# A change to a kernel

A Trainium2 kernel in raw Bass. Each change is traced through the code before it is run; then its result is given, and at the end why.

## The inputs

From the reference program:

~~~python
kernel_name = 'mk_lm_tower_d2_tok_ids512_r4_ae2697'
~~~

The reference program's inputs, by name, type and shape:

~~~text
x: int32 [1, 2048]
L0_tok_w: float32 [50257, 128]
L0_attn_w_qkv: float32 [128, 384]
L0_attn_w_proj: float32 [128, 128]
L0_ffn_gate_w: float32 [64, 128]
L0_ffn_w1: float32 [64, 128, 128]
L0_ffn_w3: float32 [64, 128, 128]
L0_ffn_w2: float32 [64, 128, 128]
L0_ffn_sw1: float32 [128, 352]
L0_ffn_sw3: float32 [128, 352]
L0_ffn_sw2: float32 [352, 128]
L1_attn_pe: float32 [2, 512, 128]
L1_attn_conv_w: float32 [128, 128, 3]
L1_attn_conv_b: float32 [128]
L1_attn_in_proj_w: float32 [384, 128]
L1_attn_in_proj_b: float32 [384]
L1_attn_out_proj_w: float32 [128, 128]
L1_attn_out_proj_b: float32 [128]
L1_attn_ln1_g: float32 [128]
L1_attn_ln1_b: float32 [128]
L1_attn_w1: float32 [256, 128]
L1_attn_b1: float32 [256]
L1_attn_w2: float32 [128, 256]
L1_attn_b2: float32 [128]
L1_attn_ln2_g: float32 [128]
L1_attn_ln2_b: float32 [128]
L1_ffn_router_w: float32 [128, 4]
L1_ffn_router_b: float32 [4]
L1_ffn_enc_w1: float32 [4, 128, 256]
L1_ffn_enc_b1: float32 [4, 256]
L1_ffn_enc_w2: float32 [4, 256, 256]
L1_ffn_enc_b2: float32 [4, 256]
L1_ffn_enc_g: float32 [4, 256]
L1_ffn_enc_beta: float32 [4, 256]
L1_ffn_attn_in_w: float32 [4, 256, 768]
L1_ffn_attn_in_b: float32 [4, 768]
L1_ffn_attn_out_w: float32 [4, 256, 256]
L1_ffn_attn_out_b: float32 [4, 256]
L1_ffn_lstm_wi_f: float32 [4, 256, 1024]
L1_ffn_lstm_wh_f: float32 [4, 256, 1024]
L1_ffn_lstm_b_f: float32 [4, 1024]
L1_ffn_lstm_wi_b: float32 [4, 256, 1024]
L1_ffn_lstm_wh_b: float32 [4, 256, 1024]
L1_ffn_lstm_b_b: float32 [4, 1024]
L1_ffn_sig_w1: float32 [4, 512, 256]
L1_ffn_sig_b1: float32 [4, 256]
L1_ffn_sig_w2: float32 [4, 256, 256]
L1_ffn_sig_b2: float32 [4, 256]
L1_ffn_tan_w1: float32 [4, 512, 256]
L1_ffn_tan_b1: float32 [4, 256]
L1_ffn_tan_w2: float32 [4, 256, 256]
L1_ffn_tan_b2: float32 [4, 256]
L1_ffn_dec_w1: float32 [4, 256, 256]
L1_ffn_dec_b1: float32 [4, 256]
L1_ffn_dec_w2: float32 [4, 256, 128]
L1_ffn_dec_b2: float32 [4, 128]
L1_ffn_dec_g: float32 [4, 128]
L1_ffn_dec_beta: float32 [4, 128]
~~~

## The kernel

This version passes the check below. Parts that the changes do not touch are left out, as marked.

~~~python
import numpy as np
from contextlib import ExitStack
import concourse.bass as bass
from concourse import mybir
# ... lines 5 to 10 stand in the diff
P = 128
T = 2048
D = 128
TILES = T // P
BLK = 512
BLKS = T // BLK
EPS = 1e-5
NEG = -1e30
HEADS = 8
HD = D // HEADS
class Core:
    def __init__(self, nc, ctx):
        self.nc = nc
        self.loaded = nc.alloc_semaphore("loaded")
        self.loaded_odd = nc.alloc_semaphore("loaded_odd")
        self.stored = nc.alloc_semaphore("stored")
        self.multiplied = nc.alloc_semaphore("multiplied")
        self.evacuated = nc.alloc_semaphore("evacuated")
        self.activated = nc.alloc_semaphore("activated")
        self.stepped = nc.alloc_semaphore("stepped")
        self.vectored = nc.alloc_semaphore("vectored")
        self.transposed = nc.alloc_semaphore("transposed")
        self.copied = nc.alloc_semaphore("copied")
        self.pooled = nc.alloc_semaphore("pooled")
        self.gathered = nc.alloc_semaphore("gathered")
        self.first, self.last = self.loaded.num, self.pooled.num
        self.count = 0
        self.psum = ctx.enter_context(nc.psum_tensor("banks", [P, 8, BLK], F32))
        self.ident = ctx.enter_context(nc.sbuf_tensor("ident", [P, P], F32))
# ... lines 40 to 42 left out
    def sb(self, mem, name, shape, dtype=F32):
        self.count += 1
        return mem.enter_context(self.nc.sbuf_tensor(f"{name}_{self.count}", shape, dtype))
    def clear(self):
        with self.nc.Block() as block:
            @block.vector
            def _(dve):
                dve.sem_clear(range(self.first, self.last + 1))
class Chain:
    def __init__(self, eng, sem):
        self.eng, self.sem, self.n = eng, sem, 0
    def __call__(self, ins):
        self.n += 1
        ins.then_inc(self.sem, 1)
        self.eng.wait_ge(self.sem, self.n)
def constants(c):
    nc = c.nc
    with nc.Block() as block:
        @block.gpsimd
        def _(pool):
            step = Chain(pool, c.pooled)
            step(nc.gpsimd.memset(c.ident[:, :], 0.0))
            step(nc.gpsimd.affine_select(out=c.ident[:, :], in_=c.ident[:, :], compare_op=ALU.not_equal,
                                         fill=1.0, base=0, pattern=[[-1, P]], channel_multiplier=1))
            step(nc.gpsimd.memset(c.identb[:, :], 0.0))
            step(nc.gpsimd.affine_select(out=c.identb[:, :], in_=c.identb[:, :], compare_op=ALU.not_equal,
                                         fill=1.0, base=0, pattern=[[-1, P]], channel_multiplier=1))
            step(nc.gpsimd.memset(c.headmask[:, :], 1.0))
            step(nc.gpsimd.affine_select(out=c.headmask[:, :], in_=c.headmask[:, :], compare_op=ALU.is_ge,
                                         fill=0.0, base=0, pattern=[[-HD, HEADS]], channel_multiplier=1))
            step(nc.gpsimd.affine_select(out=c.headmask[:, :], in_=c.headmask[:, :], compare_op=ALU.is_ge,
                                         fill=0.0, base=HD - 1, pattern=[[HD, HEADS]], channel_multiplier=-1))
# ... lines 75 to 79 left out
        def _(pool):
            nc.gpsimd.dma_start(idx[:, :], ids).then_inc(c.gathered, 16)
            pool.wait_ge(c.gathered, 16)
            for i in range(TILES):
                nc.gpsimd.indirect_dma_start(
                    out=c.x[:, i, :], out_offset=None, in_=table,
                    in_offset=bass.IndirectOffsetOnAxis(ap=idx[:, i:i + 1], axis=0),
                ).then_inc(c.gathered, 16)
            pool.wait_ge(c.gathered, 16 * (TILES + 1))
def normalize(c, src, dst, n, width, gamma=None, beta=None, loads=(), plus=None, residual=None):
    nc = c.nc
    with ExitStack() as mem:
# ... lines 92 to 95 left out
        block = mem.enter_context(nc.Block())
# ... lines 97 to 101 left out
        def _(sp):
            for to, frm in loads:
                sp.dma_start(to, frm).then_inc(c.loaded, 16)
            if loads:
                sp.wait_ge(c.loaded, 16 * len(loads))
        @block.vector
        def _(dve):
# ... lines 109 to 118 left out
            nc.vector.tensor_scalar(var[:, :], var[:, :], 1.0 / width, EPS, ALU.mult, ALU.add).then_inc(c.vectored, 1)
# ... lines 120 to 128 left out
        def _(act):
            act.wait_ge(c.vectored, 1)
            nc.scalar.activation(std[:, :], var[:, :], ACT.Sqrt).then_inc(c.activated, 1)
    c.clear()
def transpose_tiles(c, tiles):
    nc = c.nc
    with nc.Block() as block:
        @block.tensor
        def _(pe):
            for j, (sources, _) in enumerate(tiles):
                if j >= 8:
                    pe.wait_ge(c.evacuated, j - 7)
                for q, source in enumerate(sources):
                    last = nc.tensor.transpose(c.psum[:, j % 8, q * P:(q + 1) * P], source, c.ident[:, :])
                last.then_inc(c.transposed, 1)
        @block.scalar
        def _(act):
            for j, (sources, target) in enumerate(tiles):
                act.wait_ge(c.transposed, j + 1)
                nc.scalar.activation(target, c.psum[:, j % 8, :len(sources) * P], ACT.Copy).then_inc(c.evacuated, 1)
    c.clear()
def dense_features(c, xT, w, kt, mt, out, func, bias=None, loads=(), m_size=P):
    nc = c.nc
    jobs = [(m, b) for m in range(mt) for b in range(BLKS)]
    with nc.Block() as block:
        @block.sync
        def _(sp):
            for to, frm in loads:
                sp.dma_start(to, frm).then_inc(c.loaded, 16)
        @block.tensor
        def _(pe):
            if loads:
                pe.wait_ge(c.loaded, 16 * len(loads))
            for j, (m, b) in enumerate(jobs):
                if j >= 8:
                    pe.wait_ge(c.evacuated, j - 7)
                for k in range(kt):
                    last = nc.tensor.matmul(c.psum[0:m_size, j % 8, :], w(k, m), xT(k, b),
# ... lines 167 to 180 left out
def dense_tokens(c, xT, w, kt, cols, out, plus=None, loads=(), scale=None):
    nc = c.nc
    jobs = [(i, n) for i in range(TILES) for n in range(len(cols))]
    with nc.Block() as block:
        @block.sync
        def _(sp):
            for to, frm in loads:
                sp.dma_start(to, frm).then_inc(c.loaded, 16)
        @block.tensor
        def _(pe):
            if loads:
                pe.wait_ge(c.loaded, 16 * len(loads))
            for j, (i, n) in enumerate(jobs):
                if j >= 8:
                    pe.wait_ge(c.evacuated, j - 7)
                for k in range(kt):
                    last = nc.tensor.matmul(c.psum[:, j % 8, 0:cols[n]], xT(k, i), w(k, n),
# ... lines 198 to 227 left out
            def _(pool):
                step = Chain(pool, c.pooled)
                step(nc.gpsimd.memset(mask[:, :], 0.0))
                step(nc.gpsimd.affine_select(out=mask[:, :], in_=mask[:, :], compare_op=ALU.is_ge, fill=NEG,
                                             base=0, pattern=[[1, span * P]], channel_multiplier=-1))
                step(nc.gpsimd.affine_select(out=mask[:, :], in_=mask[:, :], compare_op=ALU.is_ge, fill=NEG,
                                             base=2 * w * P, pattern=[[-1, span * P]], channel_multiplier=1))
# ... lines 235 to 306 left out
        def sb(name, shape):
            return c.sb(mem, name, shape)
# ... lines 309 to 330 left out
        def _(dve):
            for h in range(HEADS):
                nc.vector.tensor_scalar(kTm[:, h, :], kT[:, :], c.headmask[:, h:h + 1], None, ALU.mult)
    c.clear()
EXPERTS0, TOPK, SHARED = 64, 8, 352
SHARED_PARTS = [(0, 128), (128, 128), (256, 96)]
def moe(c, gate_wT, w1, w3, w2, sw1, sw3, sw2):
    nc = c.nc
    with ExitStack() as mem:
        def sb(name, shape):
            return c.sb(mem, name, shape)
# ... lines 342 to 357 left out
        with nc.Block() as block:
            @block.vector
            def _(dve):
# ... lines 361 to 363 left out
                for i in range(TILES):
                    dve.wait_ge(c.vectored, i + 1)
                    last = nc.vector.match_replace(rest[:, i, :], best[:, i, :], logits[:, i, :], -3e38)
# ... lines 367 to 377 left out
            def _(act):
                act.wait_ge(c.stepped, 2)
                nc.scalar.activation(gate[:, :, :], gate[:, :, :], ACT.Exp).then_inc(c.activated, 1)
# ... lines 381 to 383 left out
def shared_expert(c, xT, s1, s3, s2):
    nc = c.nc
    parts = len(SHARED_PARTS)
# ... lines 387 to 392 left out
            def _(pe):
                for j, (m, b) in enumerate(jobs):
                    a, n = SHARED_PARTS[m]
                    if j >= 4:
                        pe.wait_ge(c.evacuated, j - 3)
                    nc.tensor.matmul(c.psum[0:n, 2 * (j % 4), :], s1[:, a:a + n], xT[:, b * BLK:(b + 1) * BLK],
                                     start=True, stop=True)
                    nc.tensor.matmul(c.psum[0:n, 2 * (j % 4) + 1, :], s3[:, a:a + n], xT[:, b * BLK:(b + 1) * BLK],
                                     start=True, stop=True).then_inc(c.multiplied, 1)
            @block.scalar
            def _(act):
                for j, (m, b) in enumerate(jobs):
                    n = SHARED_PARTS[m][1]
                    act.wait_ge(c.multiplied, j + 1)
                    if j >= 2:
                        act.wait_ge(c.evacuated, j - 1)
                    nc.scalar.activation(sig[0:n, j % 2, :], c.psum[0:n, 2 * (j % 4), :], ACT.Sigmoid).then_inc(c.activated, 1)
            @block.vector
            def _(dve):
                step = Chain(dve, c.stepped)
                for j, (m, b) in enumerate(jobs):
                    n = SHARED_PARTS[m][1]
                    h = hid[0:n, m, b * BLK:(b + 1) * BLK]
                    dve.wait_ge(c.activated, j + 1)
                    step(nc.vector.tensor_tensor(h, sig[0:n, j % 2, :], c.psum[0:n, 2 * (j % 4), :], ALU.mult))
                    nc.vector.tensor_tensor(h, h, c.psum[0:n, 2 * (j % 4) + 1, :], ALU.mult).then_inc(c.evacuated, 1)
# ... lines 419 to 422 left out
def routed_experts(c, xT, gate, w1, w3, w2):
# ... lines 424 to 426 left out
    with ExitStack() as mem:
# ... lines 428 to 434 left out
            def _(dve):
                dve.sem_inc(hidden, 2)
                dve.sem_inc(output, 6)
                dve.sem_inc(added, 4)
        with nc.Block() as block:
            @block.sync
            def _(sp):
                with sp.Fori(0, PAIRS) as pair:
                    for par in range(2):
                        sp.wait_ge(output, pair * 8 + (4 * par + 2))
                        for j, w in enumerate((w1, w3, w2)):
                            sp.dma_start(wt[:, par, j, :], w[bass.ds(pair * 2 + par, 1), :, :].rearrange("a p n -> p (a n)")
                                         ).then_inc(weights[par], 16)
            @block.tensor
            def _(pe):
# ... lines 450 to 458 left out
                def down(n0, pos):
# ... lines 460 to 462 left out
                    for t in range(4):
                        last = nc.tensor.matmul(c.psum[:, 4 + q, t * D:(t + 1) * D], hid[:, q, t * P:(t + 1) * P],
                                                wt[:, par, 2, :], start=True, stop=True)
                    last.then_inc(output, 1)
# ... lines 467 to 476 left out
            def _(act):
                with act.Fori(0, PAIRS) as pair:
                    for pos in range(8):
                        act.wait_ge(c.multiplied, pair * 8 + (pos + 1))
                        act.wait_ge(hidden, pair * 8 + (pos + 1))
                        nc.scalar.activation(sig[:, pos % 2, :], c.psum[:, 2 * (pos % 2), :], ACT.Sigmoid).then_inc(c.activated, 1)
            @block.vector
            def _(dve):
                def make_hidden(n0, pos):
                    q = pos % 2
                    dve.wait_ge(c.activated, n0 + pos + 1)
                    nc.vector.tensor_tensor(sig[:, q, :], sig[:, q, :], c.psum[:, 2 * q, :], ALU.mult).then_inc(c.stepped, 1)
                    dve.wait_ge(c.stepped, n0 + pos + 1)
                    dve.wait_ge(output, n0 + pos + 5)
                    nc.vector.tensor_tensor(hid[:, q, :], sig[:, q, :], c.psum[:, 2 * q + 1, :], ALU.mult).then_inc(hidden, 1)
                def add(n0, pos, e):
# ... lines 493 to 495 left out
                    for t in range(4):
                        i = 4 * b + t
                        last = nc.vector.scalar_tensor_tensor(
                            out=c.x[:, i, :], in0=c.psum[:, 4 + q, t * D:(t + 1) * D], scalar=gate[:, i, bass.ds(e, 1)],
                            in1=c.x[:, i, :], op0=ALU.mult, op1=ALU.add)
                    last.then_inc(added, 1)
# ... lines 502 to 511 left out
def layer1_attention(c, a):
    nc = c.nc
    with ExitStack() as mem:
        def sb(name, shape):
            return c.sb(mem, name, shape)
# ... lines 517 to 538 left out
            def _(dve):
                nc.vector.memset(xT[:, 0:1], 0.0)
                nc.vector.memset(xT[:, T + 1:T + 2], 0.0)
# ... lines 542 to 559 left out
        with nc.Block() as block:
            @block.vector
            def _(dve):
                nc.vector.tensor_tensor(h[:, :, :], h[:, :, :], out_b[:, :].unsqueeze(1).to_broadcast([P, TILES, D]), ALU.add)
# ... lines 564 to 567 left out
            dense_features(c, lambda k, b: cols(b), lambda k, m: w1[:, m * D:(m + 1) * D], 1, 2,
                           lambda m, b: hid[:, m, b * BLK:(b + 1) * BLK], ACT.Relu, bias=lambda m: b1[:, m:m + 1])
            dense_tokens(c, lambda k, i: hid[:, k, i * P:(i + 1) * P], lambda k, n: w2[:, k, :], 2, [D],
                         lambda i, n: h[:, i, :], plus=lambda i, n: b2[:, :])
        normalize(c, h[:, :, :], h[:, :, :], TILES, D, gamma=ln[:, 2, :], beta=ln[:, 3, :], plus=xn[:, :, :],
                  residual=c.x[:, :, :])
EXPERTS = 4
W = 256
KT = W // P
GROUPS = 4
GH = 4
PARTS = 6
STACK = PARTS * HD
# ... lines 581 to 586 stand in the diff
def expert_front(c, a, e, xT, zx):
    nc = c.nc
    with ExitStack() as mem:
        oT = c.sb(mem, "f_oT", [P, GROUPS, T])
        with ExitStack() as m1:
            qkv = c.sb(m1, "f_qkv", [P, TILES, 3 * W])
            with ExitStack() as m2:
                w1, b1 = c.sb(m2, "f_w1", [P, W]), c.sb(m2, "f_b1", [P, KT])
                w2, rows = c.sb(m2, "f_w2", [P, KT, W]), c.sb(m2, "f_rows", [P, 3, W])
                hid, h = c.sb(m2, "f_hid", [P, KT, T]), c.sb(m2, "f_h", [P, TILES, W])
                loads = [(w1[:, :], a["enc_w1"][e]), (b1[:, :], a["enc_b1"][e]), (w2[:, :, :], a["enc_w2"][e])]
                loads += [(rows[:, j, :], wide(a[n][e])) for j, n in enumerate(("enc_b2", "enc_g", "enc_beta"))]
                dense_features(c, lambda k, b: xT[:, b * BLK:(b + 1) * BLK], lambda k, m: w1[:, m * P:(m + 1) * P], 1, KT,
                               lambda m, b: hid[:, m, b * BLK:(b + 1) * BLK], ACT.Relu, bias=lambda m: b1[:, m:m + 1],
                               loads=loads)
                dense_tokens(c, lambda k, i: hid[:, k, i * P:(i + 1) * P], lambda k, n: w2[:, k, :], KT, [W],
                             lambda i, n: h[:, i, :], plus=lambda i, n: rows[:, 0, :])
                normalize(c, h[:, :, :], h[:, :, :], TILES, W, gamma=rows[:, 1, :], beta=rows[:, 2, :])
                transpose_tiles(c, [([h[:, 4 * b + q, k * P:(k + 1) * P] for q in range(4)], hid[:, k, b * BLK:(b + 1) * BLK])
                                    for k in range(KT) for b in range(BLKS)])
                with ExitStack() as m3:
                    win, bin_ = c.sb(m3, "f_in_w", [P, KT, 3 * W]), c.sb(m3, "f_in_b", [P, 3 * W])
                    at = [(0, BLK), (BLK, 3 * W)]
                    dense_tokens(c, lambda k, i: hid[:, k, i * P:(i + 1) * P], lambda k, n: win[:, k, at[n][0]:at[n][1]],
                                 KT, [y - x for x, y in at], lambda i, n: qkv[:, i, at[n][0]:at[n][1]],
                                 plus=lambda i, n: bin_[:, at[n][0]:at[n][1]],
# ... lines 613 to 615 left out
        wo, bo = c.sb(mem, "f_wo", [P, GROUPS, W]), c.sb(mem, "f_bo", [P, KT])
        with nc.Block() as block:
            @block.vector
            def _(dve):
                nc.vector.memset(wo[:, :, :], 0.0)
# ... lines 621 to 624 left out
        for d, way in enumerate("fb"):
            input_projection(c, hT, a["lstm_wi_" + way][e], a["lstm_b_" + way][e], zx[d], e)
def input_projection(c, hT, wi_dram, b_dram, zx, e):
    nc = c.nc
    with ExitStack() as mem:
        wi, bias = c.sb(mem, "p_wi", [P, KT, GATES]), c.sb(mem, "p_b", [P, GATES])
        stage = c.sb(mem, "p_stage", [P, 4, GATES])
        with nc.Block() as block:
            @block.sync
            def _(sp):
                sp.dma_start(wi[:, :, :], wi_dram).then_inc(c.loaded, 16)
                sp.dma_start(bias[:, :], wide(b_dram)).then_inc(c.loaded, 16)
                for i in range(TILES):
                    sp.wait_ge(c.evacuated, 2 * (i + 1))
                    sp.dma_start(zx[i * P:(i + 1) * P, :, bass.ds(e, 1), :].rearrange("t j c n -> t j (c n)"),
                                 stage[:, i % 4, :].rearrange("p (j n) -> p j n", j=4)).then_inc(c.stored, 16)
                    if i % 4 == 3:
                        sp.wait_ge(c.stored, 16 * (i + 1))
                        sp.sem_inc(c.pooled, 1)
            @block.tensor
            def _(pe):
                pe.wait_ge(c.loaded, 32)
                for j in range(2 * TILES):
# ... lines 648 to 650 left out
                    for k in range(KT):
                        last = nc.tensor.matmul(c.psum[:, j % 8, :], hT[:, k, i * P:(i + 1) * P],
                                                wi[:, k, n * BLK:(n + 1) * BLK], start=(k == 0), stop=(k == KT - 1))
                    last.then_inc(c.multiplied, 1)
            @block.vector
            def _(dve):
                dve.wait_ge(c.loaded, 32)
                for j in range(2 * TILES):
                    i, n = divmod(j, 2)
                    dve.wait_ge(c.multiplied, j + 1)
                    if j % 8 == 0 and j:
                        dve.wait_ge(c.pooled, j // 8)
                    nc.vector.tensor_tensor(stage[:, i % 4, n * BLK:(n + 1) * BLK], c.psum[:, j % 8, :],
                                            bias[:, n * BLK:(n + 1) * BLK], ALU.add).then_inc(c.evacuated, 1)
        c.clear()
def full_attention(c, qkv, oT):
    nc = c.nc
    with ExitStack() as mem:
        qs, ks = c.sb(mem, "g_qs", [P, GH, T], BF16), c.sb(mem, "g_ks", [P, GH, T], BF16)
        v4 = c.sb(mem, "g_v4", [P, TILES, GH, 32])
        sel = c.sb(mem, "g_sel", [P, GH, 32])
        neg = c.sb(mem, "g_neg_max", [P, TILES, GH])
        with nc.Block() as block:
            @block.gpsimd
            def _(pool):
                step = Chain(pool, c.pooled)
                step(nc.gpsimd.memset(sel[:, :, :], 0.0))
                step(nc.gpsimd.affine_select(out=sel[:, :, :], in_=sel[:, :, :], compare_op=ALU.not_equal, fill=1.0,
                                             base=-HD, pattern=[[-32, GH], [0, 32]], channel_multiplier=1))
                step(nc.gpsimd.memset(v4[:, :, :, HD:32], 0.0))
                step(nc.gpsimd.memset(v4[:, :, :, HD:HD + 1], 1.0))
            @block.vector
            def _(dve):
                nc.vector.memset(ks[STACK:STACK + 3, :, :], 1.0)
# ... lines 685 to 690 left out
def split_heads(c, qkv, qs, ks, v4, g):
    nc = c.nc
    with ExitStack() as mem:
# ... lines 694 to 698 left out
        def part(s, n):
# ... lines 700 to 702 left out
        with nc.Block() as block:
            @block.gpsimd
            def _(pool):
                nc.gpsimd.tensor_copy(v4[:, :, :, 0:HD], heads(qkv[:, :, bass.ds(g * (GH * HD) + 2 * W, GH * HD)]))
            @block.scalar
            def _(act):
                for level in range(3):
                    for s in range(2):
                        if level:
                            act.wait_ge(c.vectored, 2 * (level - 1) + s + 1)
# ... lines 713 to 715 left out
                for j, (h, half, s) in enumerate(jobs):
# ... lines 717 to 719 left out
                    nc.scalar.activation(ks[0:STACK, h, half * 1024:(half + 1) * 1024], bf[0:STACK, j % 8, :],
                                         ACT.Copy).then_inc(c.copied, 1)
            @block.vector
            def _(dve):
                done = 0
                for level in range(2):
                    for s in range(2):
# ... lines 727 to 729 left out
                        if level:
                            dve.wait_ge(c.vectored, s + 1)
                        nc.vector.tensor_tensor(heads(rest[s][:, :, :]), src, part(s, places[s][level][0]),
                                                ALU.subtract).then_inc(c.vectored, 1)
                for j, (h, half, s) in enumerate(jobs):
# ... lines 735 to 737 left out
                    nc.vector.tensor_copy(qs[0:STACK, h, half * 1024:(half + 1) * 1024], bf[0:STACK, j % 8, :]).then_inc(c.evacuated, 1)
            @block.tensor
            def _(pe):
                pe.wait_ge(c.activated, 12)
                for j, (h, half, s) in enumerate(jobs):
                    if j >= 8:
                        pe.wait_ge(c.copied if s else c.evacuated, (j - 8) // 2 + 1)
                    for q in range(8):
                        last = nc.tensor.transpose(bf[0:STACK, j % 8, q * P:(q + 1) * P], stacks[s][:, half * 8 + q, h, :],
                                                   c.identb[:, :])
                    last.then_inc(c.transposed, 1)
        c.clear()
def row_maxima(c, qs, ks, neg):
    nc = c.nc
    with ExitStack() as mem:
        parts = c.sb(mem, "r_parts", [P, TILES, GH, 4], BF16)
        rest = c.sb(mem, "r_rest", [P, TILES, GH])
        bf = c.psum[:, :, :].rearrange("p b f -> p (b f)").bitcast(BF16).rearrange("p (b f) -> p b f", b=8)
        with nc.Block() as block:
            @block.tensor
            def _(pe):
                for j in range(GH * TILES):
                    h, i = divmod(j, TILES)
                    if j >= 2:
                        pe.wait_ge(c.vectored, j - 1)
                    for b in range(BLKS):
                        last = nc.tensor.matmul(c.psum[:, 4 * (j % 2) + b, :], qs[0:STACK, h, i * P:(i + 1) * P],
                                                ks[0:STACK, h, b * BLK:(b + 1) * BLK], start=True, stop=True)
                    last.then_inc(c.multiplied, 1)
                pe.wait_ge(c.stepped, 5)
                pe.wait_ge(c.vectored, GH * TILES)
                for j in range(2 * GH):
                    h, half = divmod(j, 2)
                    for q in range(8):
                        last = nc.tensor.transpose(bf[STACK:STACK + 3, j, q * P:(q + 1) * P], parts[:, half * 8 + q, h, 0:3],
                                                   c.identb[:, :])
                    last.then_inc(c.transposed, 1)
            @block.vector
            def _(dve):
                for j in range(GH * TILES):
                    h, i = divmod(j, TILES)
                    dve.wait_ge(c.multiplied, j + 1)
                    nc.vector.tensor_reduce(neg[:, i, h:h + 1], c.psum[:, 4 * (j % 2):4 * (j % 2) + 4, :].rearrange("p b f -> p (b f)"),
                                            AX, ALU.max, negate=True).then_inc(c.vectored, 1)
                dve.wait_ge(c.vectored, GH * TILES)
# ... lines 783 to 789 left out
            def _(act):
                for j in range(2 * GH):
                    h, half = divmod(j, 2)
                    act.wait_ge(c.transposed, j + 1)
                    nc.scalar.activation(qs[STACK:STACK + 3, h, half * 1024:(half + 1) * 1024], bf[STACK:STACK + 3, j, :],
                                         ACT.Copy).then_inc(c.copied, 1)
        c.clear()
def attend(c, qs, ks, v4, sel, oT, g, b):
    nc = c.nc
    jobs, ahead, rows = 2 * TILES, 2, STACK + 3
    with ExitStack() as mem:
        probs = c.sb(mem, "t_probs", [P, 3, 2 * BLK])
        got, inv = c.sb(mem, "t_got", [P, BLK]), c.sb(mem, "t_inv", [P, BLK])
        with nc.Block() as block:
            @block.tensor
            def _(pe):
                def scores(n):
                    if n >= 3:
                        pe.wait_ge(c.activated, n - 2)
                    for two in range(2):
                        h = 2 * (n % 2) + two
                        last = nc.tensor.matmul(c.psum[:, 2 * (n % 3) + two, :], ks[0:rows, h, n // 2 * P:(n // 2 + 1) * P],
                                                qs[0:rows, h, bass.ds(b * BLK, BLK)], start=True, stop=True)
                    last.then_inc(c.multiplied, 1)
                for n in range(ahead):
                    scores(n)
                for n in range(jobs):
# ... lines 817 to 819 left out
                    for two in range(2):
                        h = 2 * (n % 2) + two
                        last = nc.tensor.matmul(c.psum[32 * h:32 * h + 32, 6, :], v4[:, n // 2, h, :],
                                                probs[:, n % 3, two * BLK:(two + 1) * BLK],
                                                start=(n < 2), stop=(n >= jobs - 2))
                    last.then_inc(c.copied, 1)
                pe.wait_ge(c.vectored, 1)
                nc.tensor.matmul(c.psum[:, 7, :], sel[:, :, :].rearrange("p h m -> p (h m)"), got[:, :],
                                 start=True, stop=True).then_inc(c.transposed, 1)
            @block.scalar
            def _(act):
                for n in range(jobs):
                    act.wait_ge(c.multiplied, n + 1)
                    if n >= 3:
                        act.wait_ge(c.copied, n - 2)
                    pair = c.psum[:, 2 * (n % 3):2 * (n % 3) + 2, :].rearrange("p a f -> p (a f)")
                    nc.scalar.activation(probs[:, n % 3, :], pair, ACT.Exp, scale=float(HD) ** -0.5).then_inc(c.activated, 1)
            @block.vector
            def _(dve):
                dve.wait_ge(c.copied, jobs)
                nc.vector.tensor_copy(got[:, :], c.psum[:, 6, :]).then_inc(c.vectored, 1)
                dve.wait_ge(c.transposed, 1)
                nc.vector.reciprocal(inv[:, :], c.psum[:, 7, :]).then_inc(c.vectored, 1)
                dve.wait_ge(c.vectored, 2)
                nc.vector.tensor_tensor(oT[:, bass.ds(g, 1), bass.ds(b * BLK, BLK)].rearrange("p a f -> p (a f)"),
                                        got[:, :], inv[:, :], ALU.mult)
        c.clear()
def lstms(c, a, zx, hist):
# ... lines 848 to 856 stand in the diff
        cell = c.sb(mem, "l_cell", [P, 2, UNITS])
        kept = c.sb(mem, "l_kept", [P, 2, UNITS])
        fresh = c.sb(mem, "l_fresh", [P, 2, UNITS])
        squashed = c.sb(mem, "l_squashed", [P, 2, UNITS])
# ... lines 861 to 898 stand in the diff
                for d in range(2):
                    dve.sem_inc(sems["summed"][d], 2 * CH)
                    dve.sem_inc(sems["kept"][d], 1)
        with nc.Block() as block:
            @block.sync
            def _(sp):
                with sp.Fori(0, steps // (2 * CH)) as pair:
                    for q in range(2):
                        for d in range(2):
                            at = pair * (2 * CH) + q * CH
                            sp.wait_ge(sems["summed"][d], at + CH)
                            first = at if d == 0 else at * (-1) + (steps - CH)
                            for j in range(4):
                                sp.dma_start(xin[32 * j:32 * j + EXPERTS, d, q, :, :],
                                             zx[d][bass.ds(first, CH), j, :, :].rearrange("t c n -> c t n")
# ... lines 914 to 934 stand in the diff
                                                h[:, d, u * 32:(u + 1) * 32],
                                                sel[:, half, :, :, :].rearrange("p k e f -> p (k e f)"), start=True, stop=True)
                    last.then_inc(sems["turned"][d], 1)
                products(0, None, 0)
                products(0, None, 1)
                products(1, None, 0)
                turn(0, 0)
                products(1, None, 1)
                with pe.Fori(1, steps) as s:
                    products(0, s, 0)
                    turn(1, s - 1)
                    products(0, s, 1)
                    products(1, s, 0)
                    turn(0, s)
                    products(1, s, 1)
                turn(1, steps - 1)
# ... lines 951 to 963 stand in the diff
                    return gates[:, d, n * UNITS:(n + 1) * UNITS]
                with dve.Fori(0, steps // (2 * CH)) as pair:
                    for q in range(2):
                        for d in range(2):
                            dve.wait_ge(xin_in[d][q], pair * 64 + 64)
                        dve.sem_inc(chunks, 1)
                        with dve.Fori(0, CH) as r:
                            s = pair * (2 * CH) + (r + q * CH)
# ... lines 972 to 980 stand in the diff
                                nc.vector.tensor_tensor(fresh[:, d, :], gate(d, 0), gate(d, 3), ALU.mult).then_inc(dve_step[d], 1)
                                dve.wait_ge(dve_step[d], s * 2 + 2)
                                nc.vector.tensor_tensor(cell[:, d, :], kept[:, d, :], fresh[:, d, :], ALU.add).then_inc(sems["cell_made"][d], 1)
# ... lines 984 to 1022 stand in the diff
        past = c.sb(mem, "b_past", [P, 2, KT, T])
        hid, gate, other = (c.sb(mem, n, [P, KT, T]) for n in ("b_hid", "b_gate", "b_other"))
        w1, w2 = c.sb(mem, "b_w1", [P, 2 * KT, W]), c.sb(mem, "b_w2", [P, KT, W])
        b1, b2 = c.sb(mem, "b_b1", [P, KT]), c.sb(mem, "b_b2", [P, KT])
        wd, rows = c.sb(mem, "b_wd", [P, KT, D]), c.sb(mem, "b_rows", [P, 3, D])
        def layer(src, w, kt, out, func, b, loads):
            dense_features(c, lambda k, n: src(k)[:, n * BLK:(n + 1) * BLK], lambda k, m: w[:, k, m * P:(m + 1) * P], kt, KT,
                           lambda m, n: out[:, m, n * BLK:(n + 1) * BLK], func, bias=lambda m: b[:, m:m + 1], loads=loads)
        first = [(past[:, d, k, :], hist[e, d, k, :, :]) for d in range(2) for k in range(KT)]
        for kind, func, out in (("sig", ACT.Sigmoid, gate), ("tan", ACT.Tanh, other)):
            layer(lambda k: past[:, k // KT, k % KT, :], w1, 2 * KT, hid, ACT.Relu, b1,
                  first + [(w1[:, :, :], a[kind + "_w1"][e]), (b1[:, :], a[kind + "_b1"][e]),
                           (w2[:, :, :], a[kind + "_w2"][e]), (b2[:, :], a[kind + "_b2"][e])])
            layer(lambda k: hid[:, k, :], w2, KT, out, func, b2, [])
            first = []
        with nc.Block() as block:
            @block.vector
            def _(dve):
                nc.vector.tensor_tensor(gate[:, :, :], gate[:, :, :], other[:, :, :], ALU.mult)
        layer(lambda k: gate[:, k, :], w2, KT, hid, ACT.Relu, b1,
              [(w2[:, :, :], a["dec_w1"][e]), (b1[:, :], a["dec_b1"][e]), (wd[:, :, :], a["dec_w2"][e])]
              + [(rows[:, j, :], wide(a[n][e])) for j, n in enumerate(("dec_b2", "dec_g", "dec_beta"))])
# ... lines 1045 to 1048 left out
        with nc.Block() as block:
            @block.vector
            def _(dve):
                step = Chain(dve, c.stepped)
                step(nc.vector.tensor_tensor(y, y, router[:, :, bass.ds(e, 1)].to_broadcast([P, TILES, D]), ALU.mult))
                step(nc.vector.tensor_tensor(c.x[:, :, :], c.x[:, :, :], y, ALU.add))
        c.clear()
def layer1_experts(c, a, zx, hist):
    nc = c.nc
    with ExitStack() as mem:
        router = c.sb(mem, "e_router", [P, TILES, EXPERTS])
        with ExitStack() as m1:
# ... lines 1061 to 1070 left out
            with nc.Block() as block:
# ... lines 1072 to 1074 left out
                def _(dve):
                    step = Chain(dve, c.stepped)
                    step(nc.vector.tensor_reduce(total[:, :], router[:, :, :], AX, ALU.max))
                    step(nc.vector.tensor_tensor(router[:, :, :], router[:, :, :], each(total[:, :]), ALU.subtract))
                    dve.wait_ge(c.activated, 1)
                    step(nc.vector.tensor_reduce(total[:, :], router[:, :, :], AX, ALU.add))
                    step(nc.vector.reciprocal(total[:, :], total[:, :]))
                    step(nc.vector.tensor_tensor(router[:, :, :], router[:, :, :], each(total[:, :]), ALU.mult))
                @block.scalar
                def _(act):
                    act.wait_ge(c.stepped, 2)
                    nc.scalar.activation(router[:, :, :], router[:, :, :], ACT.Exp).then_inc(c.activated, 1)
# ... lines 1087 to 1092 left out
def program(nc, a):
    with ExitStack() as ctx:
        c = Core(nc, ctx)
        zx = [nc.dram_tensor(f"projections_{d}", (T, 4, EXPERTS, W), F32).ap() for d in range(2)]
        hist = nc.dram_tensor("hidden_states", (EXPERTS, 2, KT, P, T), F32).ap()
# ... lines 1098 to 1103 left out
        with nc.Block() as block:
            @block.sync
            def _(sp):
                sp.dma_start(a["out"].rearrange("a (i p) d -> p (a i) d", p=P), c.x[:, :, :]).then_inc(c.stored, 16)
                sp.wait_ge(c.stored, 16)
# ... lines 1109 to 1140 left out
    for way in "fb":
# ... lines 1142 to 1158 left out
~~~

## The check

Each version is built for the chip and then run in the instruction-level simulator with its race detector on. The run must end, and the outputs must be finite and agree with the reference within bounds. A version can fail by a data race, a semaphore race, a deadlock, NaN or inf, wrong values, a read of memory that it has not written, or a refusal by the build. The simulator fills memory that was never written with NaN and refuses most reads of bytes that still belong to an earlier tile.

## Change 1, to the kernel above

~~~diff
--- before.py
+++ after.py
@@ -5,6 +5,7 @@
 from concourse.alu_op_type import AluOpType as ALU
 F32 = mybir.dt.float32
 BF16 = mybir.dt.bfloat16
+F16 = mybir.dt.float16
 I32 = mybir.dt.int32
 ACT = mybir.ActivationFunctionType
 AX = mybir.AxisListType.X
@@ -581,6 +582,8 @@
 GATES = 4 * W
 UNITS = W // 4
 CH = 8
+FULL = 2.0 ** 14
+TURN_AT = 16
 SUPER = 64
 def wide(row):
     return row.partition_broadcast(P)
@@ -848,9 +851,15 @@
     nc = c.nc
     steps = T
     with ExitStack() as mem:
-        wh = c.sb(mem, "l_wh", [P, 2, EXPERTS, KT, GATES])
+        wh = c.sb(mem, "l_wh", [P, 2, 2, EXPERTS, KT, GATES], F16)
+        raw = c.sb(mem, "l_raw", [P, 2, KT, GATES])
+        top = c.sb(mem, "l_top", [P, 2, EXPERTS])
+        scale = c.sb(mem, "l_scale", [P, 2, EXPERTS])
+        owner = c.sb(mem, "l_owner", [P, 4, EXPERTS])
+        own = c.sb(mem, "l_own", [P, 4, EXPERTS])
+        descale = c.sb(mem, "l_descale", [P, 2])
         sel = c.sb(mem, "l_sel", [P, 2, KT, EXPERTS, EXPERTS])
-        state = c.sb(mem, "l_state", [P, 2, KT, EXPERTS, 32])
+        state = c.sb(mem, "l_state", [P, 2, 2, KT, EXPERTS, 32], F16)
         xin = c.sb(mem, "l_xin", [P, 2, 2, CH, W])
         z = c.sb(mem, "l_z", [P, 2, W])
         gates = c.sb(mem, "l_gates", [P, 2, W])
@@ -861,38 +870,66 @@
         h = c.sb(mem, "l_h", [P, 2, UNITS])
         past = c.sb(mem, "l_past", [P, 2, 2, KT, EXPERTS, SUPER])
         sems = {}
-        for what in ("summed", "z_made", "gated", "cell_made", "squashed", "h_made", "turned", "state_made", "kept"):
+        for what in ("summed", "z_made", "gated", "cell_made", "squashed", "h_made", "turned", "state_hi", "state_lo", "kept"):
             sems[what] = [nc.alloc_semaphore(f"{what}_{d}") for d in range(2)]
         dve_step = [nc.alloc_semaphore(f"products_{d}") for d in range(2)]
         xin_in = [[nc.alloc_semaphore(f"xin_{d}_{q}") for q in range(2)] for d in range(2)]
         past_out = [nc.alloc_semaphore(f"past_{q}") for q in range(2)]
-        wh_in = nc.alloc_semaphore("wh_in")
+        wh_in = [nc.alloc_semaphore(f"wh_in_{q}") for q in range(2)]
+        split = nc.alloc_semaphore("weights_split")
         ready = nc.alloc_semaphore("constants_made")
         chunks = nc.alloc_semaphore("chunks_begun")
         with nc.Block() as block:
+            chains = [(d, e) for d in range(2) for e in range(EXPERTS)]
             @block.sync
             def _(sp):
-                for d, way in enumerate("fb"):
-                    for e in range(EXPERTS):
-                        sp.dma_start(wh[:, d, e, :, :], a["lstm_wh_" + way][e]).then_inc(wh_in, 16)
-                sp.wait_ge(wh_in, 16 * 2 * EXPERTS)
-            @block.vector
-            def _(dve):
-                nc.vector.memset(state[:, :, :, :, :], 0.0)
+                for n, (d, e) in enumerate(chains):
+                    if n >= 2:
+                        sp.wait_ge(split, n - 1)
+                    sp.dma_start(raw[:, n % 2, :, :], a["lstm_wh_" + "fb"[d]][e]).then_inc(wh_in[n % 2], 16)
+            @block.vector
+            def _(dve):
+                nc.vector.memset(state[:, :, :, :, :, :], 0.0)
                 nc.vector.memset(cell[:, :, :], 0.0)
                 nc.vector.memset(h[:, :, :], 0.0)
                 nc.vector.memset(xin[:, :, :, :, :], 0.0)
+                step = Chain(dve, c.stepped)
+                for n, (d, e) in enumerate(chains):
+                    w, size, s = raw[:, n % 2, :, :], top[:, d, e:e + 1], scale[:, d, e:e + 1]
+                    dve.wait_ge(wh_in[n % 2], 16 * (n // 2 + 1))
+                    step(nc.vector.tensor_reduce(s, w, mybir.AxisListType.XY, ALU.max, apply_absolute_value=True))
+                    nc.vector.tensor_scalar(s, s, 1e-30, None, ALU.max).then_inc(c.vectored, 1)
+                    dve.wait_ge(c.pooled, n + 1)
+                    step(nc.vector.tensor_scalar(size.bitcast(I32), size.bitcast(I32), 0x7F800000, None, ALU.bitwise_and))
+                    step(nc.vector.reciprocal(s, size))
+                    step(nc.vector.tensor_scalar(s, s, FULL, None, ALU.mult))
+                    step(nc.vector.tensor_scalar(wh[:, 0, d, e, :, :], w, s, None, ALU.mult))
+                    nc.vector.scalar_tensor_tensor(out=wh[:, 1, d, e, :, :], in0=w, scalar=s, in1=wh[:, 0, d, e, :, :],
+                                                   op0=ALU.mult, op1=ALU.subtract).then_inc(split, 1)
+                dve.wait_ge(ready, 7)
+                for d in range(2):
+                    step(nc.vector.tensor_tensor(own[:, :, :], owner[:, :, :],
+                                                 top[:, d, :].unsqueeze(1).to_broadcast([P, 4, EXPERTS]), ALU.mult))
+                    step(nc.vector.tensor_reduce(descale[:, d:d + 1], own[:, :, :], mybir.AxisListType.XY, ALU.add))
+                step(nc.vector.tensor_scalar(descale[:, :], descale[:, :], FULL ** -2, None, ALU.mult))
             @block.gpsimd
             def _(pool):
                 step = Chain(pool, ready)
                 step(nc.gpsimd.memset(sel[:, :, :, :, :], 0.0))
                 for half in range(2):
                     step(nc.gpsimd.affine_select(
-                        out=sel[:, half, :, :, :], in_=sel[:, half, :, :, :], compare_op=ALU.not_equal, fill=1.0,
+                        out=sel[:, half, :, :, :], in_=sel[:, half, :, :, :], compare_op=ALU.not_equal, fill=FULL,
                         base=-32 * half, pattern=[[-64, KT], [-1, EXPERTS], [0, EXPERTS]], channel_multiplier=1))
                     step(nc.gpsimd.affine_select(
                         out=sel[:, half, :, :, :], in_=sel[:, half, :, :, :], compare_op=ALU.is_equal, fill=0.0,
                         base=0, pattern=[[0, KT], [1, EXPERTS], [-1, EXPERTS]], channel_multiplier=0))
+                step(nc.gpsimd.memset(owner[:, :, :], 0.0))
+                step(nc.gpsimd.affine_select(out=owner[:, :, :], in_=owner[:, :, :], compare_op=ALU.not_equal, fill=1.0,
+                                             base=0, pattern=[[-32, 4], [-1, EXPERTS]], channel_multiplier=1))
+                for n, (d, e) in enumerate(chains):
+                    pool.wait_ge(c.vectored, n + 1)
+                    nc.gpsimd.partition_all_reduce(top[:, d, e:e + 1], scale[:, d, e:e + 1], P,
+                                                   bass.bass_isa.ReduceOp.max).then_inc(c.pooled, 1)
         with nc.Block() as block:
             @block.vector
             def _(dve):
@@ -914,21 +951,25 @@
                                              ).then_inc(xin_in[d][q], 16)
             @block.tensor
             def _(pe):
-                half_way = 5 * KT * EXPERTS // 8
-                def products(d, s, part):
-                    if part == 0 and s is not None:
-                        pe.wait_ge(sems["state_made"][d], s)
+                terms = [(p, w, e, k) for p, w in ((0, 0), (0, 1), (1, 0)) for e in range(EXPERTS) for k in range(KT)]
+                middle = TURN_AT
+                def products(d, s, half):
+                    if half == 0 and s is not None:
+                        pe.wait_ge(sems["state_hi"][d], s)
                         pe.wait_ge(sems["summed"][d], s + 2 * CH)
-                    for n in range(half_way) if part == 0 else range(half_way, EXPERTS * KT):
-                        e, k = divmod(n, KT)
+                    for n in range(middle) if half == 0 else range(middle, len(terms)):
+                        p, w, e, k = terms[n]
+                        if s is not None and p == 1 and terms[n - 1][0] == 0:
+                            pe.wait_ge(sems["state_lo"][d], s)
                         for j in range(4):
-                            last = nc.tensor.matmul(c.psum[32 * j:32 * j + 32, d, 0:W], state[:, d, k, e, :],
-                                                    wh[:, d, e, k, j * W:(j + 1) * W],
-                                                    start=(n == 0), stop=(n == EXPERTS * KT - 1))
-                    if part == 1:
+                            last = nc.tensor.matmul(c.psum[32 * j:32 * j + 32, d, 0:W], state[:, d, p, k, e, :],
+                                                    wh[:, w, d, e, k, j * W:(j + 1) * W],
+                                                    start=(n == 0), stop=(n == len(terms) - 1))
+                    if half == 1:
                         last.then_inc(sems["z_made"][d], 1)
                 def turn(d, s):
                     pe.wait_ge(sems["h_made"][d], s + 1)
+                    pe.wait_ge(sems["kept"][d], s + 1)
                     for q in range(4):
                         half, u = divmod(q, 2)
                         last = nc.tensor.matmul(c.psum[32 * q:32 * q + 32, 2 + d, 0:KT * EXPERTS * EXPERTS],
@@ -951,13 +992,28 @@
             @block.scalar
             def _(act):
                 nc.scalar.activation(squashed[:, :, :], h[:, :, :], ACT.Sigmoid)
-                with act.Fori(0, steps) as s:
-                    for d in range(2):
-                        act.wait_ge(sems["summed"][d], s + (2 * CH + 1))
-                        nc.scalar.activation(gates[:, d, 0:3 * UNITS], z[:, d, 0:3 * UNITS], ACT.Sigmoid).then_inc(sems["gated"][d], 1)
-                        nc.scalar.activation(gates[:, d, 3 * UNITS:W], z[:, d, 3 * UNITS:W], ACT.Tanh).then_inc(sems["gated"][d], 1)
-                        act.wait_ge(sems["cell_made"][d], s + 1)
-                        nc.scalar.activation(squashed[:, d, :], cell[:, d, :], ACT.Tanh).then_inc(sems["squashed"][d], 1)
+                def chunk(big, q, first):
+                    if not first:
+                        act.wait_ge(past_out[q], big * 64)
+                        act.sem_inc(chunks, 1)
+                    with act.Fori(0, SUPER) as r:
+                        s = big * (2 * SUPER) + (r + q * SUPER)
+                        for d in range(2):
+                            act.wait_ge(sems["summed"][d], s + (2 * CH + 1))
+                            nc.scalar.activation(gates[:, d, 0:3 * UNITS], z[:, d, 0:3 * UNITS], ACT.Sigmoid).then_inc(sems["gated"][d], 1)
+                            nc.scalar.activation(gates[:, d, 3 * UNITS:W], z[:, d, 3 * UNITS:W], ACT.Tanh).then_inc(sems["gated"][d], 1)
+                            act.wait_ge(sems["cell_made"][d], s + 1)
+                            nc.scalar.activation(squashed[:, d, :], cell[:, d, :], ACT.Tanh).then_inc(sems["squashed"][d], 1)
+                            at = r if d == 0 else r * (-1) + (SUPER - 1)
+                            diagonal = c.psum[:, 2 + d, 0:KT * EXPERTS * EXPERTS].rearrange("p (k f) -> p k f", k=KT)[:, :, ::EXPERTS + 1]
+                            act.wait_ge(sems["state_lo"][d], s + 1)
+                            nc.scalar.activation(past[:, d, q, :, :, bass.ds(at, 1)].rearrange("p k e a -> p k (e a)"),
+                                                 diagonal, ACT.Copy, scale=1.0 / FULL).then_inc(sems["kept"][d], 1)
+                chunk(0, 0, True)
+                chunk(0, 1, True)
+                with act.Fori(1, steps // (2 * SUPER)) as big:
+                    chunk(big, 0, False)
+                    chunk(big, 1, False)
             @block.vector
             def _(dve):
                 def gate(d, n):
@@ -972,9 +1028,10 @@
                             for d in range(2):
                                 at = r if d == 0 else r * (-1) + (CH - 1)
                                 dve.wait_ge(sems["z_made"][d], s + 1)
-                                nc.vector.tensor_tensor(z[:, d, :], c.psum[:, d, 0:W],
-                                                        xin[:, d, q, bass.ds(at, 1), :].rearrange("p a n -> p (a n)"),
-                                                        ALU.add).then_inc(sems["summed"][d], 1)
+                                nc.vector.scalar_tensor_tensor(
+                                    out=z[:, d, :], in0=c.psum[:, d, 0:W], scalar=descale[:, d:d + 1],
+                                    in1=xin[:, d, q, bass.ds(at, 1), :].rearrange("p a n -> p (a n)"),
+                                    op0=ALU.mult, op1=ALU.add).then_inc(sems["summed"][d], 1)
                                 dve.wait_ge(sems["gated"][d], s * 2 + 1)
                                 nc.vector.tensor_tensor(kept[:, d, :], gate(d, 1), cell[:, d, :], ALU.mult).then_inc(dve_step[d], 1)
                                 dve.wait_ge(sems["gated"][d], s * 2 + 2)
@@ -984,39 +1041,24 @@
                                 dve.wait_ge(sems["squashed"][d], s + 1)
                                 nc.vector.tensor_tensor(h[:, d, :], gate(d, 2), squashed[:, d, :], ALU.mult).then_inc(sems["h_made"][d], 1)
                                 dve.wait_ge(sems["turned"][d], s + 1)
-                                dve.wait_ge(sems["kept"][d], s + 1)
-                                nc.vector.tensor_copy(state[:, d, :, :, 0:EXPERTS].rearrange("p k e f -> p (k e) f"),
-                                                      c.psum[:, 2 + d, 0:KT * EXPERTS * EXPERTS].rearrange("p (a f) -> p a f", f=EXPERTS)
-                                                      ).then_inc(sems["state_made"][d], 1)
+                                turned = c.psum[:, 2 + d, 0:KT * EXPERTS * EXPERTS].rearrange("p (a f) -> p a f", f=EXPERTS)
+                                parts = [state[:, d, p, :, :, 0:EXPERTS].rearrange("p k e f -> p (k e) f") for p in range(2)]
+                                nc.vector.tensor_copy(parts[0], turned).then_inc(sems["state_hi"][d], 1)
+                                dve.wait_ge(sems["state_hi"][d], s + 1)
+                                nc.vector.tensor_tensor(parts[1], turned, parts[0], ALU.subtract).then_inc(sems["state_lo"][d], 1)
             @block.gpsimd
             def _(pool):
-                def chunk(big, q, first):
-                    if not first:
-                        pool.wait_ge(past_out[q], big * 64)
-                        pool.sem_inc(chunks, 1)
-                    with pool.Fori(0, SUPER) as r:
-                        s = big * (2 * SUPER) + (r + q * SUPER)
+                with pool.Fori(0, steps // (2 * SUPER)) as big:
+                    for q in range(2):
                         for d in range(2):
-                            at = r if d == 0 else r * (-1) + (SUPER - 1)
-                            pool.wait_ge(sems["state_made"][d], s + 1)
-                            diagonal = state[:, d, :, :, :].rearrange("p k e f -> p k (e f)")[:, :, 0:(EXPERTS - 1) * 33 + 1:33]
-                            nc.gpsimd.tensor_copy(past[:, d, q, :, :, bass.ds(at, 1)].rearrange("p k e a -> p k (e a)"),
-                                                  diagonal).then_inc(sems["kept"][d], 1)
-                    for d in range(2):
-                        at = big * (2 * SUPER) + q * SUPER
-                        t0 = at if d == 0 else at * (-1) + (steps - SUPER)
-                        pool.wait_ge(sems["kept"][d], at + (SUPER + 1))
-                        for k in range(KT):
-                            nc.gpsimd.dma_start(hist[:, d, k, :, bass.ds(t0, SUPER)].rearrange("e p t -> p e t"),
-                                                past[:, d, q, k, :, :]).then_inc(past_out[q], 16)
-                rounds = steps // (2 * SUPER)
-                chunk(0, 0, True)
-                chunk(0, 1, True)
-                with pool.Fori(1, rounds) as big:
-                    chunk(big, 0, False)
-                    chunk(big, 1, False)
+                            at = big * (2 * SUPER) + q * SUPER
+                            t0 = at if d == 0 else at * (-1) + (steps - SUPER)
+                            pool.wait_ge(sems["kept"][d], at + (SUPER + 1))
+                            for k in range(KT):
+                                nc.gpsimd.dma_start(hist[:, d, k, :, bass.ds(t0, SUPER)].rearrange("e p t -> p e t"),
+                                                    past[:, d, q, k, :, :]).then_inc(past_out[q], 16)
                 for q in range(2):
-                    pool.wait_ge(past_out[q], rounds * 64)
+                    pool.wait_ge(past_out[q], steps // (2 * SUPER) * 64)
 def expert_back(c, a, e, hist, router):
     nc = c.nc
     with ExitStack() as mem:
~~~

### Trace

1. Hunks in order.
- `F16`, `FULL = 2**14`, `TURN_AT = 16` are added.
- Allocations: `wh` becomes F16 hi/lo `[P,2,2,4,2,1024]`; `raw`, `top`, `scale`, `owner`, `own`, `descale` are new; `state` becomes F16 with a hi/lo dim.
- Set-up block: `state_made` becomes `state_hi`/`state_lo`; `wh_in[2]` and `split` are new; SP loads `raw[n%2]`; DVE scales and splits the weights; Pool fills `sel` with FULL, builds `owner`, and runs `partition_all_reduce`. DVE and Pool use `c.stepped`, `c.vectored`, `c.pooled`, `ready`.
- PE: 24 terms per step into banks `d`; a wait on `state_lo`; `turn` gains a wait on `kept`.
- ACT: chunked loop; it now copies the diagonal of bank `2+d` into `past`, increments `kept` and `chunks`.
- DVE: `z` via `descale`; the `kept` wait is dropped; `state` hi and lo are written from bank `2+d`.
- Pool: only the `hist` DMAs remain.

2. SBUF per partition in `lstms`. `wh`: 2·2·4·2·1024·2 B = 64 KiB, as before (2·4·2·1024·4 B). `raw` adds 2·2·1024·4 = 16 KiB. `xin` is 32 KiB, `past` 8 KiB, `state` 2 KiB, `c.x` 8 KiB. The printed total is near 140 KiB, far below about 208 KiB.

3. Slots of `raw`. Load n≥2 waits `split >= n-1`. `split` rises on the `scalar_tensor_tensor` of chain n-2, the last reader of slot n%2; the earlier readers of that slot completed under `step`. For n=2 the wait is 1, for n=7 it is 6 (chain 5, slot 1). DVE waits `wh_in[n%2] >= 16*(n//2+1)`: 16, 16, 32, ..., 64. Each slot's semaphore has one DMA in flight at a time, so the full count means that load landed.

4. DVE–Pool handshake. Chain n: the reduce into `s` is stepped, the max with 1e-30 increments `c.vectored` to n+1, Pool waits for n+1, writes `top[:, d, e]`, and increments `c.pooled`. DVE waits `c.pooled >= n+1` before it touches `size` or overwrites `s`. Do these start at zero? The printed `input_projection`, the last thing in `expert_front`, ends with `c.clear()`, which covers `loaded` to `pooled`. The call of `lstms` (lines 1087 to 1092) is left out.

5. Does `lstms` leave them clean? After set-up `c.vectored = 8`, `c.pooled = 8`, and `c.stepped = 8·5 + 2·2 + 1 = 45`. No `c.clear()` is printed in `lstms`. The next user, `expert_back`, begins with `dense_features`, whose printed waits are on `loaded` and `evacuated`, both untouched here. Its tail (167 to 180) is left out. The `Chain(dve, c.stepped)` at the end of `expert_back` comes after lines 1045 to 1048, also left out; the printed `normalize` and `transpose_tiles` each end with `c.clear()`. No printed line shows a stale wait.

6. `ready`: memset 1, four selects 2 to 5, `owner` memset 6, select 7. `dve.wait_ge(ready, 7)` matches. `owner[p,j,e]` is 1 where p − 32j − e = 0, so `descale[p,d]` is `top[d,e]`·2^-28 on rows 32j+e and 0 elsewhere. Those other rows had zero `state` columns and zero `xin` before and still yield `z = 0`. All eight `top` columns are written before `own` reads them.

7. Neighbours on DVE in set-up. The lo write reads `wh[:,0,d,e]` after its `step`. The next chain's reduce writes a different `scale` column. In the `d` loop each `own` write follows the stepped reduce that read it. The block end separates all this from the main loop.

8. Numbers. Masking with 0x7F800000 gives top = 2^k ≤ max|w|, so |w·2^14/2^k| < 2^15 = 32768, under the fp16 maximum 65504. |h| < 1 gives |turned| < 16384. hi·hi + hi·lo + lo·hi carries about 22 bits, and `descale` removes 2^14·2^14/2^k. The ACT copy's `scale=1.0 / FULL` restores h. The diagonal stride 5 over 16 columns picks 0, 5, 10, 15, which are e=f, shape [P,2,4], matching `past`.

9. PE terms. 3·4·2 = 24; half 0 runs n=0..15 (all p=0), half 1 runs n=16..23 (p=1). At n=16, `terms[15][0] == 0`, so the wait `state_lo >= s` fires before any lo read. `start` at n=0 is issued once for each quadrant j, so the four groups sit in separate quadrants. At s=None the reads see the memset zeros.

10. Overwriting `state`. DVE writes hi and lo of step s after `z_made[d] >= s+1`, which rides on the last matmul of step s; the Trainium skill (TensorE page) states that matmuls complete in program order, so all reads are done. The removed `kept` wait guarded Pool's read of `state`, which no longer exists. The lo write follows `wait_ge(state_hi, s+1)`.

11. Bank `2+d`, three engines. `kept` starts at 1. `turn(d,s)` waits `kept >= s+1`: s=0 needs 1 (seed); s=1 needs 2, set by ACT's copy of step 0; s=2047 needs 2048. That copy waited `state_lo >= s`, so DVE's two reads of step s-1 finished too. ACT's read of step s waits `state_lo >= s+1`, after both DVE reads, which satisfies the rule of the Trainium skill (PSUM page) that even two readers of one bank and quadrant must not overlap. DVE's next read follows `turned`. The bank is passed strictly PE → DVE → ACT → PE.

12. Deadlock? PE order per trip: products(0,s,0), turn(1,s-1), products(0,s,1), products(1,s,0), turn(0,s), products(1,s,1). DVE for (0,s) blocks on `turned[0]`. turn(0,s) comes after products(1,s,0), which needs `state_hi[1] >= s` (DVE (1,s-1), already past) and `summed[1] >= s+16` (same). It needs `kept[0] >= s+1` from ACT (0,s-1), earlier in ACT's order. turn(1,s-1) needs `h_made[1] >= s` and `kept[1] >= s`; ACT (1,s-1) is reached after ACT (0,s-1), which needs only turn(0,s-1). ACT (1,s-1) then blocks on `state_lo[1] >= s`, delivered after turn(1,s-1). No cycle appears at s=1, at a middle step, or at the tail `turn(1, 2047)`.

13. `past` slots. Pool waits `kept[d] >= at+65`: seed plus 64 copies, for big=0, q=0 that is 65; the last is 1984+65 = 2049 = 1+2048. Each (big,q) issues 2·2 DMAs, 64 on `past_out[q]`. ACT's `chunk(big,q)` waits `past_out[q] >= big*64` before rewriting slot q. Pool cannot issue the next round for that q until ACT has written it, so 64·big is met only by complete rounds. The final wait is 16·64 = 1024. `chunks` is incremented by ACT where Pool did it, and no printed line waits on it.

14. Operands. PSUM is written only by fp32 matmuls; fp16 goes to SBUF. Each new DVE op has at most one PSUM tensor input, and all inputs start at partition 0. Both matmul operands are F16. Pool touches SBUF only. On `partition_all_reduce` beside other Pool work, and on a builder check of fp16 outputs, the Trainium skill does not say.

15. Weighing. No printed line gives a certain fault. The riskiest new access is ACT's read of bank `2+d`, closed by `act.wait_ge(sems["state_lo"][d], s + 1)` before it and `pe.wait_ge(sems["kept"][d], s + 1)` after it. The open risks are a build refusal over fp16 or `partition_all_reduce`, and the uncleared `c.stepped`, `c.vectored`, `c.pooled` in lines left out. The forecast is a pass.

Verdict before the run: it passes the check (chance of passing: 62 in 100).

### Result

The version passed the check.

## Why change 1 passed

A near version failed with a data race:

~~~text
PsumBankConflict: PSUM bank conflict (core 0): Activation READ(banks) and the earlier DVE READ(banks) both use PSUM bank 2, partitions 0-31, and nothing orders them: the earlier instruction is DVE instruction #4147 and engine Activation is only synchronized with DVE instructions through #4146.
Prior Instruction I-8608 : DVE TensorCopy wait:S[turned_0]>=R[DVE_tmp_8583] out=[dt.float16@l_state_135_set:[[1024, 128], [32, 8], [1, 4]]] in=[dt.float32@banks_set+1024:[[4096, 128], [1, 32]]]  update:S[state_hi_0]++1
[cut]
~~~

From that version to this one:

~~~diff
--- before.py
+++ after.py
@@ -1007,5 +1007,5 @@
                             at = r if d == 0 else r * (-1) + (SUPER - 1)
                             diagonal = c.psum[:, 2 + d, 0:KT * EXPERTS * EXPERTS].rearrange("p (k f) -> p k f", k=KT)[:, :, ::EXPERTS + 1]
-                            act.wait_ge(sems["turned"][d], s + 1)
+                            act.wait_ge(sems["state_lo"][d], s + 1)
                             nc.scalar.activation(past[:, d, q, :, :, bass.ds(at, 1)].rearrange("p k e a -> p k (e a)"),
                                                  diagonal, ACT.Copy, scale=1.0 / FULL).then_inc(sems["kept"][d], 1)
~~~

The easiest place to break was PSUM bank `2 + d`, which this change gives two readers: DVE splits `turned` into the hi and lo parts of `state`, and ACT copies `diagonal` into `past`. The deciding rule is in the Trainium skill (PSUM — Partial Sum Buffer): two engines on one bank and 32-partition quadrant at once collide, even when both only read. The message applies the same rule.

The line that keeps it right is `act.wait_ge(sems["state_lo"][d], s + 1)`. `state_lo` rises on DVE's subtract, its second read of the bank, which itself follows `dve.wait_ge(sems["state_hi"][d], s + 1)`. `pe.wait_ge(sems["kept"][d], s + 1)` then holds the next `turn` until ACT's previous copy has finished.

The near version waited on `sems["turned"][d]` instead. DVE waits on the same count, so both engines were released by one matmul with nothing between them. The message names the prior access as I-8608, the `TensorCopy` that waits on `turned_0` and updates `state_hi_0`, reading `banks_set+1024`, which is 2·512 and so bank 2, `d = 0`. The ACT instruction is cut; it is likely the `diagonal` copy.

Before the change DVE was the only reader of that bank, since Pool took the diagonal from `state` in SBUF. Behaviour on a chip: not run.

The trace in hindsight. Step 11 decided it, naming the rule and both waits; its counts recompute. Step 12 is false in "ACT (0,s-1), which needs only turn(0,s-1)": that trip waits on `summed`, `cell_made` and `state_lo[0] >= s`, plus `past_out[q]` at a later chunk start. None closes a cycle, so the finding stands. Step 14 is loose: "Both matmul operands are F16" holds for `products` only, since `turn` multiplies the F32 `h` and `sel`, and "fp32 matmuls" is true of all of them only for what they write to PSUM. Steps 4 and 5 rested on left-out lines: the call of `lstms`, the tail of `dense_features`, and the lines before the last `Chain(dve, c.stepped)`. The result settles, for the build and simulator, the doubts over fp16 operands, `partition_all_reduce`, and the semaphores left at 45, 8 and 8.

To carry over. When a change adds a ScalarE read of a PSUM bank and quadrant that VectorE also reads, check that the two engines' reads are ordered with each other, as here by a wait on the increment of VectorE's last read of that bank, and not only after the matmul that both depend on. Check also that the next matmul into the bank waits for the new reader.
